# A change to a kernel

A Trainium2 kernel in raw Bass. Each change is traced through the code before it is run; then its result is given, and at the end why.

## The inputs

From the reference program:

~~~python
kernel_name = 'mk_decoder_preln_d1_seqx_r2_029c3d'
~~~

The reference program's inputs, by name, type and shape:

~~~text
x: float32 [4, 1024, 512]
ctx_1024: float32 [4, 1024, 512]
L0_attn_Wqkv: float32 [512, 1536]
L0_attn_bqkv: float32 [1536]
L0_attn_Wout: float32 [512, 512]
L0_attn_bout: float32 [512]
L0_xattn_wq: float32 [512, 512]
L0_xattn_bq: float32 [512]
L0_xattn_wk: float32 [512, 512]
L0_xattn_bk: float32 [512]
L0_xattn_wv: float32 [512, 512]
L0_xattn_bv: float32 [512]
L0_xattn_wo: float32 [512, 512]
L0_xattn_bo: float32 [512]
L0_xattn_pos_bias: float32 [1024, 1024]
L0_xattn_gamma: float32 [512]
L0_xattn_beta: float32 [512]
L0_xattn_w1: float32 [512, 2048]
L0_xattn_b1: float32 [2048]
L0_xattn_w2: float32 [2048, 512]
L0_xattn_b2: float32 [512]
L0_ffn_w1: float32 [2048, 512]
L0_ffn_conv_w: float32 [2048, 1, 3]
L0_ffn_conv_b: float32 [2048]
L0_ffn_w2: float32 [512, 2048]
~~~

## The kernel

This version passes the check below. Parts that the changes do not touch are left out, as marked.

~~~python
import math
from contextlib import ExitStack
import concourse.bass as bass
from concourse import mybir
F32 = mybir.dt.float32
F32R = mybir.dt.float32r
BF16 = mybir.dt.bfloat16
I32 = mybir.dt.int32
ALU = mybir.AluOpType
ACT = mybir.ActivationFunctionType
AX = mybir.AxisListType
P = 128
B, T, D = 4, 1024, 512
HEADS, DH = 16, 32
HID = 2048
N = B * T
KB = D // P
TB = T // P
HALF = 512
HT = HALF // P
# ... lines 21 to 23 left out
    def sb(name, shape, dt=F32):
        return (tiles or ctx).enter_context(nc.sbuf_tensor(f"{stage}_{name}", shape, dt))
# ... lines 26 to 33 left out
    def sem(name):
        semaphores.append(nc.alloc_semaphore(f"{stage}_{name}"))
        return semaphores[-1]
# ... lines 37 to 48 left out
def identity(pool, tile, step):
    pool.memset(tile, 0.0).then_inc(step, 1)
    pool.wait_ge(step, 1)
    pool.affine_select(out=tile, in_=tile, compare_op=ALU.not_equal, fill=1.0, base=0,
                       pattern=[[-1, P]], channel_multiplier=1).then_inc(step, 1)
def rsqrt(dve, var, root, half, square, step, base):
    n = 0
    def done(instruction):
# ... lines 57 to 59 left out
        dve.wait_ge(step, base + n)
    done(dve.tensor_scalar(half, var, EPS, None, ALU.add))
    done(dve.tensor_scalar(root.bitcast(I32), half.bitcast(I32), -0.5, RSQRT_SEED, ALU.mult, ALU.add))
    for _ in range(4):
        done(dve.scalar_tensor_tensor(out=square, in0=root, scalar=-0.5, in1=root, op0=ALU.mult, op1=ALU.mult))
        done(dve.tensor_tensor(square, square, half, ALU.mult))
# ... lines 66 to 72 stand in the diff
    PER_HALF = QF + HT
    ACC, RING = 4, 4
    LATE = QF - 2
    STEPS = 2 * HT + RSQRT_STEPS
    ROUND = 1.5 * 2.0 ** 23
# ... lines 78 to 86 stand in the diff
        w_sum = sb("w_sum", [P, 2])
        w_scale = sb("w_scale", [P, 2])
        ones = sb("ones", [P, P])
# ... lines 90 to 95 stand in the diff
        bias_qk = sb("bias_qk", [P, QF])
        bias_v = sb("bias_v", [P, D])
        x_in = sb("x_in", [P, 2, HT, D])
        normed = sb("normed", [P, 2, HT, D])
        stats = sb("stats", [P, 2, HT, 6])
        moments = sb("moments", [P, 2, HT, 2])
        rstd = sb("rstd", [P, 2, HT])
        nt_half = sb("nt_half", [P, HT])
# ... lines 104 to 115 stand in the diff
        wq_step = sem("wq_step")
        wq_const = sem("wq_const")
        wq_scaled = sem("wq_scaled")
# ... lines 119 to 127 left out
        w_lo_ready = [sem(f"w_lo_ready{c}") for c in range(KB)]
# ... lines 129 to 140 left out
        qk_stored = [sem(f"qk_stored{s}") for s in range(RING)]
# ... lines 142 to 152 left out
        with nc.Block() as block:
            @block.sync
            def _(sp):
                sp.dma_start(x_in[:, 0], x_half[0]).then_inc(x_loaded[0], 16)
                for c in range(KB):
                    sp.dma_start(w_raw[:, c], w_rows[:, c]).then_inc(w_loaded[c], 16)
                sp.dma_start(x_in[:, 1], x_half[1]).then_inc(x_loaded[1], 16)
                def pair(b, last):
                    for h in range(2):
# ... lines 162 to 166 left out
                        for f in range(QF):
                            sp.wait_ge(qk_lo_ready, RING + n * QF + f + 1)
                            sp.dma_start(qk_parts[f // KB, bass.ds(b, 1), f % KB, :, :, h * HALF:(h + 1) * HALF]
                                         .rearrange("a p s t -> p (a s) t"),
                                         qk_out[:, f % RING].bitcast(F32)).then_inc(qk_stored[f % RING], 16)
                        for t in range(HT):
                            sp.wait_ge(acc_read, ACC + n * PER_HALF + QF + t + 1)
                            sp.dma_start(v_rows[bass.ds(b, 1), :, h * HALF + t * P:h * HALF + (t + 1) * P]
# ... lines 175 to 183 stand in the diff
                    sp.wait_ge(v_stored[t], 2 * B * 16)
            @block.gpsimd
            def _(pool):
                with nc.allow_non_contiguous_dma(reason="a small bias vector"):
                    pool.dma_start(bias_raw[:, :], columns(bqkv, 0, 2 * D)).then_inc(bias_loaded, 16)
                pool.dma_start(bias_v[:, :], row(bqkv, 2 * D, D)).then_inc(bias_loaded, 16)
                pool.sem_inc(qk_lo_ready, RING)
                identity(pool, ident[:, :], ident_step)
                for c in (1, 3):
                    pool.wait_ge(w_hi_ready, c + 1)
                    pool.tensor_tensor(w_lo[:, c], w_raw[:, c], w_hi[:, c].bitcast(F32), ALU.subtract).then_inc(w_lo_ready[c], 1)
# ... lines 195 to 197 left out
                pool.tensor_copy(ident16[:, :], ident[:, :]).then_inc(wq_const, 1)
                def load_for_sum(k):
                    m, q = k % 2, k // 2
                    past(pool, wq_summed, k - 1)
                    pool.dma_start(wide(wq_raw, m), wq_source[m][q]).then_inc(wq_loaded[m], 16)
# ... lines 203 to 214 left out
                def pair(b, weights):
                    for h in range(2):
                        n = b * 2 + h
                        for f in range(QF):
                            pool.wait_ge(qk_hi_ready, n * QF + f + 1)
                            pool.tensor_tensor(qk_out[:, f % RING, 1], qk_full[:, f % RING],
                                               qk_out[:, f % RING, 0].bitcast(F32), ALU.subtract)\
                                .then_inc(qk_lo_ready, 1)
                            if weights == "sum" and (h, f) in LOADS:
                                load_for_sum(2 + LOADS.index((h, f)))
                            if weights == "round" and f == 0:
# ... lines 226 to 240 stand in the diff
                def turn(n, h):
                    pe.wait_ge(norm_ready, (n + 1) * HT)
                    for c in range(KB):
                        pe.wait_ge(xlo_ready, n * KB + c + 1)
                        for t in range(HT):
                            last = pe.transpose(turned[:, c % 2, t * P:(t + 1) * P],
                                                normed[:, h, t, c * P:(c + 1) * P], ident[:, :])
# ... lines 248 to 252 left out
                def turn_group(n, m):
                    i = 2 * group_of(n) + m
                    pe.wait_ge(wq_rounded, i + 1)
                    for j in range(2):
                        past(pe, wq_copied, 2 * (i - 1) + j + 1)
                        bank = wq_turned[:, j].bitcast(BF16)
                        for k in range(2 * j, 2 * j + 2):
                            for c in range(4):
                                at = (k % 2) * D + c * P
                                last = pe.transpose(bank[:, at:at + P], wide(wq_int, m)[:, c, k * P:(k + 1) * P], ident16[:, :])
                        last.then_inc(wq_turned_ready, 1)
                def products(n, h, weights):
                    for f in range(PER_HALF):
# ... lines 266 to 271 left out
                        for c in range(KB):
                            if f == 0:
                                pe.wait_ge(w_lo_ready[c], 1)
# ... lines 275 to 299 left out
            def _(act):
# ... lines 301 to 304 left out
                def sum_group(k):
                    m, q = k % 2, k // 2
                    act.wait_ge(wq_loaded[m], (q + 1) * 16)
                    act.activation(wq_raw[:, m], wq_raw[:, m], ACT.Abs, accum_out=w_sums[:, m, q:q + 1]).then_inc(wq_summed, 1)
# ... lines 309 to 318 left out
                def pair(b, last, weights):
                    for h in range(2):
# ... lines 321 to 324 left out
                        for f in range(QF):
# ... lines 326 to 329 left out
                            act.copy(qk_out[:, f % RING, 0], qk_full[:, f % RING]).then_inc(qk_hi_ready, 1)
# ... lines 331 to 337 left out
                def round_w(c):
                    act.wait_ge(w_loaded[c], 16)
                    act.copy(w_hi[:, c], w_raw[:, c]).then_inc(w_hi_ready, 1)
# ... lines 341 to 350 left out
            def _(dve):
                dve.sem_inc(acc_read, ACC)
                dve.sem_inc(xlo_ready, 2)
                def normalise(n, h):
# ... lines 355 to 363 left out
                    for t in range(HT):
                        dve.tensor_scalar(normed[:, h, t], x_in[:, h, t], moments[:, h, t, 0:1],
                                          rstd[:, h, t:t + 1], ALU.subtract, ALU.mult).then_inc(norm_ready, 1)
# ... lines 367 to 373 left out
                def empty(n, f):
                    i = n * PER_HALF + f
                    dve.wait_ge(acc_ready, i + 1)
                    if f < QF:
                        dve.wait_ge(qk_lo_ready, n * QF + f + 1)
                        dve.tensor_scalar(qk_full[:, f % RING], acc[:, f % ACC], SCALE if f < KB else 1.0,
                                          bias_qk[:, f:f + 1], ALU.mult, ALU.add).then_inc(acc_read, 1)
                    else:
                        past(dve, v_stored[f - QF], n * 16)
                        dve.tensor_tensor(v_out[:, f - QF], acc[:, f % ACC], bias_v[:, :], ALU.add).then_inc(acc_read, 1)
                def mean_weights():
# ... lines 385 to 388 left out
                    dve.tensor_scalar(w_mean, w_sum[:, :], 1.0 / (HID * D), FLOOR, ALU.mult, ALU.max).then_inc(wq_step, 2)
                    dve.wait_ge(wq_step, 4)
                    dve.reciprocal(w_scale[:, :], w_mean).then_inc(wq_step, 2)
                    dve.wait_ge(wq_step, 6)
                def round_group(n, m):
                    i = 2 * group_of(n) + m
                    dve.wait_ge(wq_scaled, i + 1)
                    dve.tensor_scalar(wq_raw[:, m], wq_raw[:, m], ROUND + 1, ROUND - 1, ALU.min, ALU.max).then_inc(wq_clipped, 1)
                    dve.wait_ge(wq_clipped, i + 1)
                    past(dve, wq_turned_ready, 2 * (i - 1))
                    dve.tensor_scalar(wq_int[:, m], wq_raw[:, m], -ROUND, None, ALU.add).then_inc(wq_rounded, 1)
# ... lines 400 to 415 left out
                def split_w(c):
                    dve.wait_ge(w_hi_ready, c + 1)
                    dve.tensor_tensor(w_lo[:, c], w_raw[:, c], w_hi[:, c].bitcast(F32), ALU.subtract).then_inc(w_lo_ready[c], 1)
# ... lines 419 to 422 left out
                dve.tensor_scalar(bias_qk[:, 0:KB], bias_raw[:, 0:KB], SCALE, None, ALU.mult).then_inc(bias_ready, 1)
                dve.tensor_copy(bias_qk[:, KB:QF], bias_raw[:, KB:QF]).then_inc(bias_ready, 1)
                dve.wait_ge(bias_ready, 2)
                dve.wait_ge(x_loaded[1], 16)
                normalise(1, 1)
                pair(0, False, False)
# ... lines 429 to 442 stand in the diff
    STACK = 3 * DH
    SPAN = 2 * T - P
    HB = TB // 2
# ... lines 446 to 459 stand in the diff
        den = sb("den", [P, 2, JT, GH])
        rden = sb("rden", [P, JT, GH])
        rden_wide = sb("rden_wide", [P, JT, GH, DH])
        rdenT = sb("rdenT", [P, QG])
        out_full = sb("out_full", [P, QG])
        out_parts = sb("out_parts", [P, 2, QG], F32R)
# ... lines 466 to 475 stand in the diff
        table_ready = sem("table_ready")
        scores_ready = sem("scores_ready")
# ... lines 478 to 493 left out
        q_dram = qk_parts[0].rearrange("b g p s t -> (b g) p s t")
        k_dram = qk_parts[1].rearrange("b g p s t -> (b g) p s t")
# ... lines 496 to 505 left out
        order_of = {half: sum(bank_of[h] == bank_of[half] for h in halves[:m]) for m, half in enumerate(halves)}
# ... lines 507 to 512 left out
        def exists(turn, group, back):
            return not (isinstance(turn, int) and turn * G + group < back)
        def turns(engine, body):
            body(0)
            with engine.Fori(1, TURNS - 1) as turn:
                body(turn)
            body(TURNS - 1)
        def final(turn):
            return isinstance(turn, int) and turn == TURNS - 1
        with nc.Block() as block:
            @block.sync
# ... lines 524 to 536 stand in the diff
                        if not first:
                            sp.wait_ge(pv_step, (turn * G - 1) * TB + c + 1)
                        sp.dma_start(v_in[:, c], v_dram[bass.ds(turn, 1), :, c].rearrange("a p d -> p (a d)"))\
                          .then_inc(v_loaded[c], 16)
                def load_first():
                    sp.wait_ge(wout_step, 2)
                    sp.dma_start(first["x_in"][:, :, :], half_of(x, 0)).then_inc(x_loaded, 16)
                    sp.wait_ge(out_stored, KB * G * 16)
                    for g in range(KB):
                        sp.dma_start(first["o_in"][:, g].bitcast(F32), o_parts[0, g, :, :, 0:HALF]).then_inc(first_loaded, 16)
                turns(sp, body)
                load_first()
                sp.wait_ge(first_loaded, KB * 16)
            @block.gpsimd
# ... lines 551 to 577 stand in the diff
                    pool.wait_ge(out_hi_ready, group + 1)
                    pool.tensor_tensor(out_parts[:, 1], out_full[:, :], out_parts[:, 0].bitcast(F32), ALU.subtract)\
                        .then_inc(out_lo_ready, 1)
                def split_wout():
                    raw = first["x_in"][:, :, :]
                    pool.wait_ge(wout_loaded, 32)
                    pool.tensor_copy(first["w_hi"][:, :, :], raw).then_inc(wout_step, 1)
# ... lines 585 to 591 stand in the diff
                        if exists(turn, qg, 2):
                            low_part(turn, qg)
                turns(pool, body)
                pool.wait_ge(x_loaded, 16)
                for t in range(HT):
                    pool.tensor_tensor(first["x_in"][:, t], first["x_in"][:, t], first["bias"][:, :], ALU.add).then_inc(x_biased, 1)
                low_part(TURNS, 0)
                low_part(TURNS, 1)
                pool.wait_ge(x_biased, HT)
            @block.tensor
            def _(pe):
# ... lines 603 to 616 stand in the diff
                    pe.wait_ge(probs_ready, u + 1)
                    for x in range(2):
                        half = (i % PER_GROUP, x)
                        bank, done = bank_of[half], earlier(turn, i, x)
                        if not (isinstance(done, int) and done == 0):
# ... lines 622 to 624 left out
                        for c in range(HB):
                            k = x * HB + c
                            last = pe.transpose(turned[:, bank, c], probs[:, i % 4, k * P:(k + 1) * P], ident[:, :])
                        last.then_inc(turned_ready[bank], 1)
                def times_v(turn, qg, c):
# ... lines 630 to 637 left out
                    for h in range(GH):
                        rows = slice(h * DH, (h + 1) * DH)
# ... lines 640 to 642 left out
                def turn_den(turn, qg):
                    group = turn * G + qg - 1
                    pe.wait_ge(wide_ready, group + 1)
                    if isinstance(turn, int) and turn == TURNS:
                        pe.wait_ge(copied[den_bank], TURNS * G * per_bank[den_bank])
# ... lines 648 to 674 left out
            def _(act):
# ... lines 676 to 715 left out
                def body(turn):
                    for i in range(UNITS):
                        if not (final(turn) and i + 1 >= UNITS):
                            exp(*shifted(turn, i, 1))
                        if not (isinstance(turn, int) and turn == 0 and i == 0):
# ... lines 721 to 727 left out
                copy(TURNS - 1, UNITS - 1, 0)
                copy(TURNS - 1, UNITS - 1, 1)
                for i in range(PER_GROUP):
                    before(TURNS, i)
                round_out(TURNS, 1)
                store_out(TURNS, 1)
# ... lines 734 to 754 stand in the diff
                    bank = bank_of[i % PER_GROUP, 1]
                    dve.wait_ge(turned_ready[bank], earlier(turn, i, 1) + 1)
                    if i % PER_GROUP == 0 and exists(turn, qg, 2):
# ... lines 758 to 760 left out
                def before(turn, i):
                    qg, k = i // PER_GROUP, i % PER_GROUP
                    if k == 0 and exists(turn, qg, 2):
                        group = turn * G + qg - 2
                        dve.wait_ge(rdenT_ready, group + 1)
                        if not (isinstance(group, int) and group == 0):
                            dve.wait_ge(out_lo_ready, group)
                        dve.wait_ge(pv_step, (group + 1) * TB)
                        dve.tensor_tensor(out_full[:, :], out_acc[:, 0:QG], rdenT[:, :], ALU.mult).then_inc(out_ready, 1)
                    if k == 1 and exists(turn, qg, 1):
# ... lines 771 to 776 left out
                        dve.tensor_copy(rden_wide[:, :, :, :], rden[:, :, :].unsqueeze(3).to_broadcast([P, JT, GH, DH]))\
                            .then_inc(wide_ready, 1)
                def body(turn):
                    for i in range(UNITS):
                        if not (final(turn) and i + 2 >= UNITS):
                            maximum(*shifted(turn, i, 2))
                        if not (isinstance(turn, int) and turn == 0 and i == 0):
# ... lines 784 to 787 left out
                maximum(0, 0)
                maximum(0, 1)
                turns(dve, body)
# ... lines 791 to 797 stand in the diff
    GROUP = 32
    STACK = 3 * GROUP
    assert NH == TB
    with ExitStack() as ctx:
        sb, ps, sem = memory(nc, ctx, "mix_in")
        NAMES = ("out", "k", "v", "q")
        SOURCES = dict(k=wk, v=wv, q=wq)
        w_hi = {m: sb(f"w{m}_hi", [P, KB, D], F32R) for m in NAMES[1:]}
# ... lines 806 to 825 stand in the diff
        e0 = sb("e0", [P, TB])
        far = sb("far", [P, 2, 3, GROUP])
        e0_far = sb("e0_far", [P, STACK])
        ewT_hi = sb("ewT_hi", [P, 2, ADJ * P], F32R)
        ewT_lo = sb("ewT_lo", [P, 2, ADJ * P], F32R)
        e0_stack = sb("e0_stack", [STACK, T], F32R)
        kT = sb("kT", [P, KB, T])
        vT = sb("vT", [P, KB, T])
        w_raw = vT[:, :, :].rearrange("p (i a) (b n) -> p i (a b) n", i=2, n=D)
# ... lines 835 to 838 left out
        o_in = [[first_in["o_in"][:, :, s] for s in range(2)], [eT_hi, eT_lo]]
        x_in = [first_in["x_in"][:, :, :], q_tiles[:, :, :]]
# ... lines 841 to 845 left out
        w_hi_ready, w_lo_ready = sem("w_hi_ready"), sem("w_lo_ready")
# ... lines 847 to 895 left out
        with nc.Block() as block:
            @block.sync
            def _(sp):
# ... lines 899 to 907 left out
                def load_ctx(n):
                    past(sp, emb_ready, n * HT)
                    sp.dma_start(ctx_in[:, :, :], half_of(ctx_rows, n)).then_inc(ctx_loaded, 16)
                def store(n):
                    sp.wait_ge(norm_ready, (n + 1) * HT)
                    sp.dma_start(half_of(x1_rows, n), x1[:, n % 2]).then_inc(x1_stored[n % 2], 16)
                def store_emb(n):
                    for t in range(HT):
                        sp.wait_ge(bo_added, n * HT + t + 1)
                        sp.dma_start(tile_of(emb_rows, n * HT + t), emb_bo[:, t % 2]).then_inc(emb_stored[t % 2], 16)
# ... lines 918 to 922 left out
                def store_band(t):
                    sp.wait_ge(ew_lo_ready, 2 * (t + 1))
                    for i, tile in enumerate((ewT_hi, ewT_lo)):
                        near, cols = near_columns(t)
                        sp.dma_start(ewT_parts[t, :, i, cols], tile[:, t % 2, cols].bitcast(F32)).then_inc(ew_stored[t % 2], 16)
                def load_w(i):
                    past(sp, w_lo_ready, i - 2)
                    sp.dma_start(w_raw[:, i % 2], SOURCES[NAMES[i]].rearrange("(c p) n -> p c n", p=P)).then_inc(w_loaded[i % 2], 16)
# ... lines 931 to 963 left out
                sp.dma_start(e0_rows, e0_stack[:, :].bitcast(F32)).then_inc(e0_stored, 16)
# ... lines 965 to 975 left out
            def _(pool):
# ... lines 977 to 985 left out
                def embed(n):
                    pool.wait_ge(ctx_loaded, (n + 1) * 16)
                    for t in range(HT):
                        i = n * HT + t
                        pool.wait_ge(norm_ready, i + 1)
                        pool.tensor_tensor(emb[:, t], emb[:, t], ctx_in[:, t], ALU.add).then_inc(emb_ready, 1)
                def embed_bo(n):
                    if n == 0:
                        pool.wait_ge(biases_loaded, 4 * 16)
                    for t in range(HT):
                        pool.wait_ge(emb_ready, n * HT + t + 1)
                        past(pool, emb_stored[t % 2], (n * (HT // 2) + t // 2) * 16)
                        pool.tensor_tensor(emb_bo[:, t % 2], emb[:, t], bias_o[:, :], ALU.add).then_inc(bo_added, 1)
                def mask_band(t):
                    near, cols = near_columns(t)
                    pool.wait_ge(band_loaded[t % 2], (t // 2 + 1) * 16)
                    for c, sign in ((0, 1), (2, -1)):
                        side = band[:, t % 2, c * P:(c + 1) * P]
                        if t - 1 + c in near:
                            pool.affine_select(out=side, in_=side, compare_op=ALU.is_gt, fill=0.0, base=0,
                                               pattern=[[sign, P]], channel_multiplier=-sign).then_inc(band_masked, 1)
# ... lines 1007 to 1013 left out
                def step(n, h, more, b):
# ... lines 1015 to 1020 left out
                    if h == 1:
                        for f in range(KB):
                            pool.wait_ge(v_read, n * KB + f + 1)
                            pool.wait_ge(ek_ready, b * KB + f + 1)
                            pool.tensor_tensor(vT[:, f], vT[:, f], kT[:, f], ALU.mult).then_inc(ekv_ready, 1)
# ... lines 1026 to 1031 left out
            def _(pe):
# ... lines 1033 to 1060 left out
                def step(n, h, more, b):
                    hi, lo = lambda c: eT_hi[:, c], lambda c: eT_lo[:, c]
                    pe.wait_ge(elo_ready, 2 + (n + 1) * KB)
                    first = isinstance(n, int) and n == 0
                    if first:
                        pe.wait_ge(w_lo_ready, NAMES.index("k"))
# ... lines 1067 to 1072 left out
                    if first:
                        pe.wait_ge(w_lo_ready, NAMES.index("v"))
# ... lines 1075 to 1077 left out
                    if first:
                        pe.wait_ge(w_lo_ready, NAMES.index("q"))
# ... lines 1080 to 1092 left out
                def turn_band(t):
# ... lines 1094 to 1098 left out
                    pe.transpose(band_turned[0:STACK, ADJ * P:], e0_far[:, :], ident[:, :]).then_inc(band_turned_ready, 1)
# ... lines 1100 to 1104 left out
            def _(act):
                def round_w(i, m):
                    act.wait_ge(w_loaded[i % 2], (i + 1) // 2 * 16)
                    act.copy(w_hi[m][:, :, :], w_raw[:, i % 2]).then_inc(w_hi_ready, 1)
                def round_emb(n, h):
                    for c in range(KB):
                        act.wait_ge(turned_ready, n * KB + c + 1)
                        act.copy(eT_hi[:, c], turned[:, c % 2]).then_inc(ehi_ready, 1)
                def step(n, h, more, b):
                    for tile, bias, ready, read, stored in ((kT, bias_k, k_ready, k_read, ek_stored),
# ... lines 1115 to 1119 left out
                        if n == 0 and tile is vT:
                            act.wait_ge(w_lo_ready, len(NAMES) - 1)
# ... lines 1122 to 1133 left out
                    for t in range(HT):
# ... lines 1135 to 1139 left out
                        act.dma_start(tile_of(expq_rows, i), expq[:, t % 2]).then_inc(expq_stored[t % 2], 16)
# ... lines 1141 to 1153 left out
            def _(dve):
# ... lines 1155 to 1188 left out
                def step(n, h, more, b):
# ... lines 1190 to 1219 left out
                    part = e0_stack[GROUP:2 * GROUP, n * P:(n + 1) * P]
# ... lines 1221 to 1236 left out
def mix_out(nc, ctx, ident, ewT_parts, e0_rows, wo, gamma, beta, emb_rows, expq_rows, ek_cols, ekv_cols, sum_cols, a_rows):
    ADJ = 3
    GROUP = 32
    STACK = 3 * GROUP
    CR = 4
    KINDS = ("den", "num", "out")
    ACC, LAG = 4, 2
    AHEAD = 2
    STEPS = 2 * HT + RSQRT_STEPS
    with ExitStack() as tiles:
        sb, ps, sem = memory(nc, ctx, "mix_out", tiles=tiles)
# ... lines 1248 to 1252 left out
        w_raw = z[:, 0]
# ... lines 1254 to 1282 left out
        setup_step = sem("setup_step")
        setup_done = sem("setup_done")
        w_hi_ready, w_lo_ready = sem("w_hi_ready"), sem("w_lo_ready")
# ... lines 1286 to 1410 left out
        def tensor(pe, next_turn):
# ... lines 1412 to 1451 left out
            def free_bank(b, s, kind):
                at = len(KINDS) * s + KINDS.index(kind)
# ... lines 1454 to 1536 left out
        def vector(dve, next_split, next_weights):
            def split_sums(b):
                for i in range(2):
                    dve.wait_ge(sums_hi, b * 2 + i + 1)
                    part = sums[2 * GROUP:STACK, i]
# ... lines 1542 to 1615 left out
def cross_ffn(nc, ctx, ident, w1, b1, w2, b2, gamma, beta, a_rows, x1_rows, w_mean, x2_rows, xq_parts, x_units, before, a_saved):
# ... lines 1617 to 1620 left out
    RING = 2
# ... lines 1622 to 1628 left out
    with ExitStack() as tiles:
        sb, ps, sem = memory(nc, ctx, "cross_ffn", tiles=tiles)
# ... lines 1631 to 1668 left out
        w_hi_ready, w_lo_ready = sem("w_hi_ready"), sem("w_lo_ready")
# ... lines 1670 to 1982 left out
def quantised_ffn(nc, ctx, ident, w1T_parts, conv_w, conv_b, w2T_parts, w_mean, x2_rows, xq_parts, x_units, out_rows, used, saved):
# ... lines 1984 to 1986 left out
    CR, ACC = 4, 2
# ... lines 1988 to 1991 left out
    SCALE_STEPS = 5
# ... lines 1993 to 1997 left out
    with ExitStack() as tiles:
        sb, ps, sem = memory(nc, ctx, "quantised_ffn", tiles=tiles)
# ... lines 2000 to 2056 left out
        def finish_at(s):
            j, part = product_at(s - 1)
# ... lines 2059 to 2076 left out
        def sync(sp):
            sem, count = saved["x2"]
            sp.wait_ge(sem, UNITS * count)
            for s in range(END):
# ... lines 2081 to 2083 left out
                j, part = product_at(s)
# ... lines 2085 to 2100 left out
        def gpsimd(pool):
            pool.wait_ge(*used["w1"])
# ... lines 2103 to 2108 left out
            pool.wait_ge(*used["w2"])
# ... lines 2110 to 2122 left out
            def set_diag(u):
                pool.wait_ge(scale_step, (u + 1) * SCALE_STEPS)
                past(pool, spread_ready, u)
                pool.tensor_tensor(diag[:, :, :], ident[:, :].unsqueeze(1).to_broadcast([P, HT, P]),
                                   h_scale[:, :].unsqueeze(2).to_broadcast([P, HT, P]), ALU.mult).then_inc(diag_ready, 1)
# ... lines 2128 to 2131 left out
            def scale_block(i):
# ... lines 2133 to 2138 left out
                pool.tensor_tensor(h_scaled[:, i % 2], h[:, u % 2, f], scale_row[:, u % 2], ALU.mult).then_inc(h_scaled_ready, 1)
# ... lines 2140 to 2164 left out
        def tensor(pe):
# ... lines 2166 to 2189 left out
            def w2_product(j, part):
# ... lines 2191 to 2193 left out
                if t == 0:
                    pe.wait_ge(hq_ready, u * HB + 4 * part + 4)
# ... lines 2196 to 2200 left out
            for s in range(END):
                if s < SLOTS:
                    block_product(s)
                j, part = product_at(s)
# ... lines 2205 to 2271 left out
        def vector(dve):
# ... lines 2273 to 2288 left out
            def add_left(i):
# ... lines 2290 to 2293 left out
                dve.scalar_tensor_tensor(out=centre[:, i % 2], in0=y[:, u % 2, i % YR, 0:HALF], scalar=taps[:, f, 0:1], in1=centre[:, i % 2],
                                         op0=ALU.mult, op1=ALU.add).then_inc(left_added, 1)
            def add_right(i):
# ... lines 2297 to 2299 left out
                dve.scalar_tensor_tensor(out=conv[:, i % CR], in0=y[:, u % 2, i % YR, 2:HALF + 2], scalar=taps[:, f, 2:3], in1=centre[:, i % 2],
                                         op0=ALU.mult, op1=ALU.add).then_inc(right_added, 1)
# ... lines 2302 to 2306 left out
            def scales(u):
                base = u * SCALE_STEPS
# ... lines 2309 to 2311 left out
                dve.wait_ge(scale_step, base + 1)
                dve.tensor_scalar(h_max[:, :], h_max[:, :], FLOOR, None, ALU.max).then_inc(scale_step, 1)
                dve.wait_ge(scale_step, base + 2)
                dve.reciprocal(h_inverse[:, :], h_max[:, :]).then_inc(scale_step, 1)
                past(dve, out_done, (u - 2) * HT)
                dve.tensor_scalar(h_unit[:, u % 3], h_max[:, :], w_mean[:, 1:2], 1.0 / LIMIT, ALU.mult, ALU.mult).then_inc(scale_step, 1)
                dve.wait_ge(scale_step, base + 4)
                dve.tensor_scalar(h_scale[:, :], h_inverse[:, :], LIMIT, None, ALU.mult).then_inc(scale_step, 1)
# ... lines 2320 to 2325 left out
            def finish_last(t):
# ... lines 2327 to 2331 left out
                dve.scalar_tensor_tensor(out=out[:, j % 2], in0=last_bank(t), scalar=h_unit[:, LAST % 3, t:t + 1], in1=x2_in[:, j % 4],
                                         op0=ALU.mult, op1=ALU.add).then_inc(out_done, 1)
# ... lines 2334 to 2392 left out
def decoder_layer(nc, x, ctx_1024, attn_Wqkv, attn_bqkv, attn_Wout, attn_bout, wq, bq, wk, bk, wv, bv, wo, bo, pos_bias,
                  gamma, beta, xw1, xb1, xw2, xb2, w1, conv_w, conv_b, w2, out):
    def dram(name, shape, dt=F32):
        return nc.dram_tensor(name, shape, dt, kind="Internal").ap()
    def rows(tensor):
        return tensor.rearrange("b t d -> (b t) d")
    qk_parts = dram("qk_parts", [2, B, KB, P, 2, T])
    v_rows = dram("v_rows", [B, KB, T, P])
    o_parts = dram("o_parts", [B, KB, P, 2, T])
    x1_rows, emb_rows, expq_rows = (dram(name, [N, D]) for name in ("x1_rows", "emb_rows", "expq_rows"))
    ek_cols, ekv_cols = dram("ek_cols", [B, KB, P, T]), dram("ekv_cols", [B, KB, P, T])
    sum_cols = dram("sum_cols", [B, 2, KB, P, TB])
    a_rows, x2_rows = dram("a_rows", [N, D]), dram("x2_rows", [N, D])
    ewT_parts, e0_rows = dram("ewT_parts", [TB, P, 2, 3 * P]), dram("e0_rows", [96, T])
    xq_parts, x_units = dram("xq_parts", [N // P, P, D], BF16), dram("x_units", [N])
    w1T_parts, w2T_parts = dram("w1T_parts", [KB, P, HID], BF16), dram("w2T_parts", [HID // P, P, D], BF16)
# ... lines 2409 to 2421 stand in the diff
                         rows(out))
INPUTS = ["x", "ctx_1024", "L0_attn_Wqkv", "L0_attn_bqkv", "L0_attn_Wout", "L0_attn_bout",
          "L0_xattn_wq", "L0_xattn_bq", "L0_xattn_wk", "L0_xattn_bk", "L0_xattn_wv", "L0_xattn_bv",
# ... lines 2425 to 2427 left out
def kernel(**inputs):
# ... lines 2429 to 2436 left out
    out = nc.dram_tensor("out", [B, T, D], F32, kind="ExternalOutput").ap()
# ... lines 2438 to 2440 left out
~~~

## The check

Each version is built for the chip and then run in the instruction-level simulator with its race detector on. The run must end, and the outputs must be finite and agree with the reference within bounds. A version can fail by a data race, a semaphore race, a deadlock, NaN or inf, wrong values, a read of memory that it has not written, or a refusal by the build. The simulator fills memory that was never written with NaN and refuses most reads of bytes that still belong to an earlier tile. The race detector takes semaphore waits and drains, with what follows from them, as order. Queue order serves between TensorE's matmuls and transposes, except in the row-tile case below; on another engine it does not order a compute instruction's write after an earlier compute instruction's read, whatever the distance. It also counts as data races, when nothing orders them, two engines on one PSUM bank and 32-partition quadrant, reads included; two matmuls from different row tiles of one tiling mode into one bank and quadrant; and two Pool instructions in which different Q7 cores both read or both write the same 16 partitions, the cores being counted from each operand's start partition. A wait on an engine's compute instruction covers its earlier compute instructions. Most reads of SBUF or PSUM bytes last written under another tensor's name are refused, padding included.

## Change 1, to the kernel above

~~~diff
--- before.py
+++ after.py
@@ -66,7 +66,7 @@
         done(dve.scalar_tensor_tensor(out=root, in0=square, scalar=1.5, in1=root, op0=ALU.add, op1=ALU.mult))
     return n
 RSQRT_STEPS = 14
-def project_qkv(nc, ident, x, Wqkv, bqkv, ffn_w1, ffn_w2, qk_parts, v_rows, w1T_parts, w2T_parts, w_mean):
+def project_qkv(nc, ident, x, Wqkv, bqkv, ffn_w1, ffn_w2, qk_parts, v_rows, w1T_parts, w2T_parts, w_mean, stacks, tables, slopes):
     SCALE = DH ** -0.5
     W3 = 3 * D
     QF = 2 * KB
@@ -78,9 +78,9 @@
     FLOOR = 1e-5
     WC = HID
     FIRST_GROUP = 2
+    SLOPE = 2.0 ** -(2.0 ** -(math.log2(HEADS) - 3))
     with ExitStack() as ctx:
         sb, ps, sem = memory(nc, ctx, "qkv")
-        wq_raw = sb("wq_raw", [P, 2, WC])
         wq_int = sb("wq_int", [P, 2, WC], BF16)
         wq_T = sb("wq_T", [P, 2, WC], BF16)
         w_sums = sb("w_sums", [P, 2, 4])
@@ -90,6 +90,7 @@
         ident16 = sb("ident16", [P, P], BF16)
         round_up = sb("round_up", [P, 1])
         w_raw = sb("w_raw", [P, KB, W3])
+        wq_raw = w_raw[:, :, :].rearrange("p c n -> p (c n)")[:, 0:2 * WC].rearrange("p (m n) -> p m n", m=2)
         w_hi = sb("w_hi", [P, KB, W3], F32R)
         w_lo = sb("w_lo", [P, KB, W3], F32R)
         bias_raw = sb("bias_raw", [P, QF])
@@ -104,12 +105,17 @@
         nt_square = sb("nt_square", [P, HT])
         xT_hi = sb("xT_hi", [P, 2, KB, HALF], F32R)
         xT_lo = sb("xT_lo", [P, 2, KB, HALF], F32R)
-        qk_full = sb("qk_full", [P, RING, HALF])
+        qk_full = w_raw[:, :, :].rearrange("p c n -> p (c n)")[:, 2 * WC:].rearrange("p (r t) -> p r t", r=RING)
         qk_out = sb("qk_out", [P, RING, 2, HALF], F32R)
         v_out = sb("v_out", [P, HT, D])
         turned = ps("turned", [P, 2, HALF])
         acc = ps("acc", [P, ACC, HALF])
         wq_turned = ps("wq_turned", [P, 2, HALF])
+        first_heads = sem("first_heads")
+        slopes_set, offsets_ready = sem("slopes_set"), sem("offsets_ready")
+        distance_ready, first_table = sem("distance_ready"), sem("first_table")
+        distance = tables[:, 0]
+        offsets = distance.bitcast(I32)
         wq_loaded = [sem(f"wq_loaded{m}") for m in range(2)]
         wq_summed = sem("wq_summed")
         wq_total = sem("wq_total")
@@ -175,9 +181,18 @@
                                          .rearrange("a g p d -> p (a g) d"),
                                          v_out[:, t].rearrange("p (g d) -> p g d", g=KB))\
                               .then_inc(v_stored[t], 16)
+                def load_heads():
+                    for s in range(RING):
+                        sp.wait_ge(qk_stored[s], 2 * (QF // RING) * 16)
+                    for place, (i, h, order) in enumerate(((0, 0, (0, 1, 0)), (1, 0, (0, 0, 1)), (1, 1, (0, 0, 1)))):
+                        for r, part in enumerate(order):
+                            sp.dma_start(stacks[r * DH:(r + 1) * DH, place].bitcast(F32),
+                                         qk_parts[i, 0, 0, h * DH:(h + 1) * DH, part]).then_inc(first_heads, 16)
                 with sp.Fori(0, B - 1) as b:
                     pair(b, False)
+                load_heads()
                 pair(B - 1, True)
+                sp.wait_ge(first_heads, 9 * 16)
                 for s in range(RING):
                     sp.wait_ge(qk_stored[s], 2 * B * (QF // RING) * 16)
                 for t in range(HT):
@@ -226,15 +241,27 @@
                                 load_group(n)
                         if weights == "round":
                             store_group(n)
+                for c in (0, 2):
+                    pool.wait_ge(w_lo_ready[c], 1)
                 for k in range(2):
                     load_for_sum(k)
                 pair(0, "sum")
                 pool.wait_ge(wq_summed, 8)
                 for b in range(1, B - 1):
                     pair(b, "round")
+                pool.iota(offsets, pattern=[[1, 2 * T - P]], base=P - T, channel_multiplier=-1).then_inc(offsets_ready, 1)
+                for h in range(HEADS):
+                    pool.memset(slopes[:, h // 4, h % 4:h % 4 + 1], SLOPE ** h).then_inc(slopes_set, 1)
+                pool.wait_ge(slopes_set, HEADS)
+                for b in range(1, B):
+                    pool.tensor_copy(slopes[:, b * (HEADS // 4):(b + 1) * (HEADS // 4)], slopes[:, 0:HEADS // 4]).then_inc(slopes_set, 1)
                 pair(B - 1, None)
+                pool.wait_ge(distance_ready, 1)
+                pool.wait_ge(slopes_set, HEADS + B - 1)
+                pool.tensor_tensor(tables[:, 1], distance, slopes[:, 0, 0:1].to_broadcast([P, 2 * T - P]), ALU.mult).then_inc(first_table, 1)
                 for m in range(2):
                     pool.wait_ge(wq_stored[m], 4 * 16)
+                pool.wait_ge(first_table, 1)
             @block.tensor
             def _(pe):
                 pe.wait_ge(ident_step, 2)
@@ -429,14 +456,15 @@
                 mean_weights()
                 for b in range(1, B - 1):
                     pair(b, False, True)
+                dve.wait_ge(offsets_ready, 1)
+                dve.scalar_tensor_tensor(out=distance, in0=offsets, scalar=-1.0, in1=offsets, op0=ALU.mult, op1=ALU.min).then_inc(distance_ready, 1)
                 pair(B - 1, True, False)
-def attend(nc, ident, qk_parts, v_rows, o_parts, x, Wout, bout, first):
+def attend(nc, ident, qk_parts, v_rows, o_parts, x, Wout, bout, first, stacks, tables, slopes):
     GH = P // DH
     QG = 2 * P
     JT = QG // P
     G = T // QG
     NG = HEADS // GH
-    SLOPE = 2.0 ** -(2.0 ** -(math.log2(HEADS) - 3))
     PER_GROUP = GH * JT
     UNITS = G * PER_GROUP
     TURNS = B * HEADS // GH
@@ -446,14 +474,15 @@
     BIG = 3.0e38
     with ExitStack() as ctx:
         sb, ps, sem = memory(nc, ctx, "attend")
-        q_stack = sb("q_stack", [STACK, GH, T], F32R)
-        k_stack = sb("k_stack", [STACK, GH, T], F32R)
+        q_late = sb("q_late", [STACK, GH - 1, T], F32R)
+        k_late = sb("k_late", [STACK, GH - 2, T], F32R)
+        q_stack = [stacks[0:STACK, 0]] + [q_late[:, h] for h in range(GH - 1)]
+        k_stack = [stacks[0:STACK, 1 + h] for h in range(2)] + [k_late[:, h] for h in range(GH - 2)]
         v_in = sb("v_in", [P, TB, P])
-        neg_distance = sb("neg_distance", [P, SPAN])
-        offsets = neg_distance.bitcast(I32)
-        slopes = sb("slopes", [P, TURNS, GH])
+        neg_distance = tables[:, 0]
         slope_now = sb("slope_now", [P, GH])
-        bias_table = sb("bias_table", [P, GH, SPAN])
+        table_late = sb("table_late", [P, GH - 1, SPAN])
+        bias_table = [tables[:, 1]] + [table_late[:, h] for h in range(GH - 1)]
         neg_max = sb("neg_max", [P, 4])
         probs = sb("probs", [P, 4, T])
         probsT = sb("probsT", [P, 2, TB, GH, QG])
@@ -466,10 +495,7 @@
         scores = ps("scores", [P, 2, T])
         turned = ps("turned", [P, 3, HB, P])
         out_acc = ps("out_acc", [P, 2 * QG])
-        setup_step = sem("setup_step")
         wait_taken = sem("wait_taken")
-        offsets_ready = sem("offsets_ready")
-        distance_ready = sem("distance_ready")
         qk_loaded = [sem(f"qk_loaded{h}") for h in range(GH)]
         v_loaded = [sem(f"v_loaded{c}") for c in range(TB)]
         slope_ready = sem("slope_ready")
@@ -524,13 +550,13 @@
             def _(sp):
                 def body(turn):
                     first = isinstance(turn, int) and turn == 0
-                    for h in range(GH):
+                    for h in range(1 if first else 0, GH):
                         if not first:
                             sp.wait_ge(scores_ready, turn * UNITS - PER_GROUP + JT * (h + 1))
                         rows = slice(h * DH, (h + 1) * DH)
-                        for stack, dram, order in ((k_stack, k_dram, (0, 0, 1)), (q_stack, q_dram, (0, 1, 0))):
+                        for stack, dram, order in ((k_stack, k_dram, (0, 0, 1)), (q_stack, q_dram, (0, 1, 0)))[first and h == 1:]:
                             for r, s in enumerate(order):
-                                sp.dma_start(stack[r * DH:(r + 1) * DH, h].bitcast(F32),
+                                sp.dma_start(stack[h][r * DH:(r + 1) * DH].bitcast(F32),
                                              dram[bass.ds(turn, 1), rows, s].rearrange("a p t -> p (a t)"))\
                                   .then_inc(qk_loaded[h], 16)
                     for c in range(TB):
@@ -551,27 +577,19 @@
             def _(pool):
                 pool.dma_start(first["x_in"][:, :, :], Wout.rearrange("(c p) n -> p c n", p=P)).then_inc(wout_loaded, 16)
                 pool.dma_start(first["bias"][:, :], row(bout, 0, D)).then_inc(wout_loaded, 16)
-                pool.iota(offsets[:, :], pattern=[[1, SPAN]], base=P - T, channel_multiplier=-1).then_inc(offsets_ready, 1)
-                for h in range(HEADS):
-                    pool.memset(slopes[:, h // GH, h % GH:h % GH + 1], SLOPE ** h).then_inc(setup_step, 1)
-                pool.wait_ge(setup_step, HEADS)
-                for b in range(1, B):
-                    pool.tensor_copy(slopes[:, b * NG:(b + 1) * NG], slopes[:, 0:NG]).then_inc(setup_step, 1)
-                pool.wait_ge(setup_step, HEADS + B - 1)
-                pool.wait_ge(distance_ready, 1)
-                def tables(turn):
+                def make_tables(turn):
                     first = isinstance(turn, int) and turn == 0
                     if not first:
-                        pool.wait_ge(table_ready, turn * GH)
+                        pool.wait_ge(table_ready, turn * GH - 1)
                         pool.sem_inc(wait_taken, 1)
                     pool.tensor_copy(slope_now[:, :], slopes[:, bass.ds(turn, 1)].rearrange("p a h -> p (a h)"))\
                         .then_inc(slope_ready, 1)
-                    for h in range(GH):
+                    for h in range(1 if first else 0, GH):
                         if not first:
                             pool.wait_ge(max_ready, turn * UNITS - PER_GROUP + JT * (h + 1))
-                        if h == 0:
+                        if h == (1 if first else 0):
                             pool.wait_ge(slope_ready, turn + 1)
-                        pool.tensor_tensor(bias_table[:, h], neg_distance[:, :], slope_now[:, h:h + 1].to_broadcast([P, SPAN]),
+                        pool.tensor_tensor(bias_table[h], neg_distance, slope_now[:, h:h + 1].to_broadcast([P, SPAN]),
                                            ALU.mult).then_inc(table_ready, 1)
                 def low_part(turn, qg):
                     group = turn * G + qg - 2
@@ -585,7 +603,7 @@
                     pool.wait_ge(wout_step, 1)
                     pool.tensor_tensor(first["w_lo"][:, :, :], raw, first["w_hi"][:, :, :].bitcast(F32), ALU.subtract).then_inc(wout_step, 1)
                 def body(turn):
-                    tables(turn)
+                    make_tables(turn)
                     if isinstance(turn, int) and turn == 0:
                         split_wout()
                     for qg in range(G):
@@ -603,14 +621,14 @@
                 def score(turn, i):
                     qg, h, j = split(i)
                     u = turn * UNITS + i
-                    if qg == 0 and j == 0:
-                        pe.wait_ge(qk_loaded[h], (turn + 1) * 6 * 16)
+                    if qg == 0 and j == 0 and not (h == 0 and isinstance(turn, int) and turn == 0):
+                        pe.wait_ge(qk_loaded[h], (turn * 6 + (0, 3, 6, 6)[h]) * 16)
                     if not (isinstance(u, int) and u < 2):
                         pe.wait_ge(max_ready, u - 1)
                     queries = slice(qg * QG + j * P, qg * QG + (j + 1) * P)
                     for k in range(T // HALF):
-                        last = pe.matmul(scores[:, i % 2, k * HALF:(k + 1) * HALF], q_stack[:, h, queries],
-                                         k_stack[:, h, k * HALF:(k + 1) * HALF], start=True, stop=True)
+                        last = pe.matmul(scores[:, i % 2, k * HALF:(k + 1) * HALF], q_stack[h][:, queries],
+                                         k_stack[h][:, k * HALF:(k + 1) * HALF], start=True, stop=True)
                     last.then_inc(scores_ready, 1)
                 def turn_probs(turn, i):
                     u = turn * UNITS + i
@@ -734,21 +752,18 @@
                 act.wait_ge(out_stored, TURNS * G * 16)
             @block.vector
             def _(dve):
-                dve.wait_ge(offsets_ready, 1)
-                dve.scalar_tensor_tensor(out=neg_distance[:, :], in0=offsets[:, :], scalar=-1.0, in1=offsets[:, :],
-                                         op0=ALU.mult, op1=ALU.min).then_inc(distance_ready, 1)
                 def maximum(turn, i):
                     qg, h, j = split(i)
                     u = turn * UNITS + i
-                    if qg == 0 and j == 0:
-                        dve.wait_ge(table_ready, turn * GH + h + 1)
+                    if qg == 0 and j == 0 and not (isinstance(turn, int) and turn * GH + h == 0):
+                        dve.wait_ge(table_ready, turn * GH + h)
                     if not (isinstance(u, int) and u < 4):
                         t, k = shifted(turn, i, -4)
                         dve.wait_ge(turned_ready[bank_of[k % PER_GROUP, 1]], earlier(t, k, 1) + 1)
                     dve.wait_ge(scores_ready, u + 1)
                     dve.sem_inc(wait_taken, 1)
                     at = T - P - (qg * QG + j * P)
-                    dve.tensor_tensor_reduce(probs[:, i % 4], scores[:, i % 2], bias_table[:, h, at:at + T], -1.0, BIG,
+                    dve.tensor_tensor_reduce(probs[:, i % 4], scores[:, i % 2], bias_table[h][:, at:at + T], -1.0, BIG,
                                              ALU.add, ALU.min, neg_max[:, i % 4:i % 4 + 1]).then_inc(max_ready, 1)
                 def copy(turn, i):
                     qg, h, j = split(i)
@@ -791,7 +806,7 @@
                 for i in range(PER_GROUP):
                     before(TURNS, i)
                 before(TURNS, PER_GROUP)
-def mix_in(nc, ident, x, ctx_rows, o_parts, first_in, wq, bq, wk, bk, wv, bv, bo, x1_rows, emb_rows, expq_rows, ek_cols, ekv_cols, sum_cols, pos_bias, ewT_parts, e0_rows):
+def mix_in(nc, ident, x, ctx_rows, o_parts, first_in, stacks, tables, wq, bq, wk, bk, wv, bv, bo, x1_rows, emb_rows, expq_rows, ek_cols, ekv_cols, sum_cols, pos_bias, ewT_parts, e0_rows):
     STEPS = 2 * HT + RSQRT_STEPS
     NH = 2 * B
     ADJ = 3
@@ -806,20 +821,21 @@
         w_lo = {m: sb(f"w{m}_lo", [P, KB, D], F32R) for m in NAMES[1:]}
         w_hi["out"], w_lo["out"] = first_in["w_hi"], first_in["w_lo"]
         bias_out = first_in["bias"]
-        bias_o = sb("bias_o", [P, D])
+        bias_o = tables[:, 1, (HT + 2) * D - (2 * T - P):(HT + 3) * D - (2 * T - P)]
         bias_q = sb("bias_q", [P, D])
         bias_k = sb("bias_k", [P, KB])
         bias_v = sb("bias_v", [P, KB])
-        ctx_in = sb("ctx_in", [P, HT, D])
+        free = tables[:, :, :].rearrange("p a n -> p (a n)")
+        ctx_in = free[:, 0:HT * D].rearrange("p (t d) -> p t d", d=D)
         x1 = sb("x1", [P, 2, HT, D])
         emb = sb("emb", [P, HT, D])
-        emb_bo = sb("emb_bo", [P, 2, D])
+        emb_bo = free[:, HT * D:(HT + 2) * D].rearrange("p (t d) -> p t d", d=D)
         stats = sb("stats", [P, HT, 6])
         moments = sb("moments", [P, HT, 2])
         rstd = sb("rstd", [P, HT])
         nt_half = sb("nt_half", [P, HT])
         nt_square = sb("nt_square", [P, HT])
-        eT_hi = sb("eT_hi", [P, KB, HALF], F32R)
+        eT_hi = stacks[:, 0:2].rearrange("p a (c t) -> p (a c) t", t=HALF)
         eT_lo = sb("eT_lo", [P, KB, HALF], F32R)
         band = sb("band", [P, 2, ADJ * P])
         band_max = sb("band_max", [P, TB])
@@ -2409,13 +2425,17 @@
     with ExitStack() as ctx:
         ident = ctx.enter_context(nc.sbuf_tensor("ident", [P, P], F32))
         w_mean = ctx.enter_context(nc.sbuf_tensor("w_mean", [P, 2], F32))[:, :]
-        project_qkv(nc, ident, x, attn_Wqkv, attn_bqkv, w1, w2, qk_parts, v_rows, w1T_parts, w2T_parts, w_mean)
         with ExitStack() as carried:
             sb, _, _ = memory(nc, carried, "carried", own=False)
+            stacks = sb("stacks", [P, 3, T], F32R)
+            tables = sb("tables", [P, 2, 2 * T - P])
+            slopes = sb("slopes", [P, B * (HEADS // 4), 4])
+            project_qkv(nc, ident, x, attn_Wqkv, attn_bqkv, w1, w2, qk_parts, v_rows, w1T_parts, w2T_parts, w_mean,
+                        stacks, tables, slopes)
             first = dict(w_hi=sb("wout_hi", [P, KB, D], F32R), w_lo=sb("wout_lo", [P, KB, D], F32R),
                          o_in=sb("o_in", [P, KB, 2, HALF], F32R), x_in=sb("x_in", [P, HT, D]), bias=sb("bias_out", [P, D]))
-            attend(nc, ident, qk_parts, v_rows, o_parts, rows(x), attn_Wout, attn_bout, first)
-            mix_in(nc, ident, rows(x), rows(ctx_1024), o_parts, first, wq, bq, wk, bk, wv, bv, bo,
+            attend(nc, ident, qk_parts, v_rows, o_parts, rows(x), attn_Wout, attn_bout, first, stacks, tables, slopes)
+            mix_in(nc, ident, rows(x), rows(ctx_1024), o_parts, first, stacks, tables, wq, bq, wk, bk, wv, bv, bo,
                    x1_rows, emb_rows, expq_rows, ek_cols, ekv_cols, sum_cols, pos_bias, ewT_parts, e0_rows)
         mix_out_and_ffns(nc, ident, ewT_parts, e0_rows, wo, gamma, beta, emb_rows, expq_rows, ek_cols, ekv_cols, sum_cols, a_rows,
                          xw1, xb1, xw2, xb2, gamma, beta, x1_rows, w_mean, x2_rows, xq_parts, x_units, w1T_parts, conv_w, conv_b, w2T_parts,
~~~

### Trace

1. Hunks in order.
   - `project_qkv` takes `stacks, tables, slopes`; `SLOPE` moves in.
   - `wq_raw` becomes words 0..4095 of `w_raw`, and `qk_full` words 4096..6143.
   - New semaphores: `first_heads`, `slopes_set`, `offsets_ready`, `distance_ready`, `first_table`.
   - SP gains `load_heads` (9 DMAs into `stacks`).
   - Pool gains waits on `w_lo_ready[0]` and `[2]`, then iota, slopes and the head 0 table. DVE gains the distance op.
   - `attend`: late stacks and tables become lists, and the counts of `qk_loaded` and `table_ready` change.
   - `mix_in`: `bias_o`, `ctx_in`, `emb_bo` lie in `tables`, and `eT_hi` in `stacks`.
   - The caller allocates the carried tensors before `project_qkv`.

2. Geometry of `w_raw`: KB*W3 = 4*1536 = 6144 words. Chunks: 0 = 0..1535, 1 = 1536..3071, 2 = 3072..4607, 3 = 4608..6143. `wq_raw` m=0 is 0..2047 (chunks 0, 1) and m=1 is 2048..4095 (chunks 1, 2). `qk_full` has 2048 words, which equals RING*HALF: slot 0 in chunk 2, slots 1..3 in chunk 3. The views do not overlap each other and keep the name `w_raw`.

3. Can DVE write `qk_full` while chunks 2 and 3 are still read? `empty` has `dve.wait_ge(acc_ready, i + 1)`. Within the first product, ahead of its `acc_ready` increment, PE does `pe.wait_ge(w_lo_ready[c], 1)` for every c. Those increments follow the subtractions, which follow the ACT copies through `w_hi_ready`. All reads of the chunks precede the first `qk_full` write.

4. Can the first `load_for_sum` overwrite `w_raw` under a reader? For k = 0 and 1, `past(pool, wq_summed, k - 1)` asks for nothing positive. DVE reads chunks 0 and 2, and the new waits cover those. The ACT reads of chunks 0..2 precede DVE's `split_w(2)`, behind `w_hi_ready` 3. Pool itself reads chunk 1: `pool.tensor_tensor(w_lo[:, c], w_raw[:, c], ...)` with c = 1, incrementing `w_lo_ready[1]`. No printed Pool line waits on `w_lo_ready[1]`.
   The DMA for k=0 writes words 0..2047, so 1536..2047 of chunk 1. The DMA for k=1 writes 2048..3071 of it.

5. Could something else order them? Pool's later `wait_ge(w_hi_ready, 4)` concerns ACT. `w_lo_ready[0]` and `[2]` come from DVE, whose `split_w` waits only on ACT. The subtraction for c = 3 and the `ident16` copy follow on Pool with no printed wait on their own increments.
   The Trainium skill (GPSIMD Engine Reference) states that consecutive Pool instructions are no barrier among the Q7 cores, and that completion gates only what waits on the semaphore. Descriptors come from a pair of cores. The check likewise does not let Pool's queue order serve a write after an earlier compute instruction's read. Lines 195 to 197 are left out; a wait there on a later Pool compute instruction's increment would cover the read, and none is visible.

6. `load_heads`: each batch stores 2 halves * 2 per slot = 4 DMAs per slot, so 64. The wait is 2*2*16 = 64, after three batches have been issued. The printed lines do not include the `qk_out` reuse waits (326 to 329), so serial stores per slot cannot be checked there. Orders match: q uses (0,1,0), k uses (0,0,1). Nine increments of 16 match `first_heads` 144.

7. Distance and table. Pool's iota precedes `pair(B - 1, None)`, and DVE waits on it before its own last pair. Pool waits on `distance_ready` only after that pair: no cycle. `slopes_set` reaches 16, then 19, and both values are waited on. `tables[:, 1]` gets slope 1 for head 0, as `SLOPE ** 0`. All operands are SBUF, legal for Pool.

8. `qk_loaded`: turn 0 adds 0, 3, 6, 6 for heads 0..3, since `[first and h==1:]` drops k for head 1. Turn t, head 1 waits for 6t+3; head 3 for 6t+6. These match. For the middle turn 7, head 0 waits for 42, its seven loads of six.

9. `table_ready`: turn 0 makes 3 and later turns 4. Head h of turn t is increment 4t+h: turn 1 head 0 is 4, and the last turn 15 head 3 is 63. Pool's reuse wait is 4t-1, all earlier tables. The `slope_ready` wait moves to h = 1 on turn 0 only. No mismatch.

10. `mix_in` views: `ctx_in` 0..2047, `emb_bo` 2048..3071, `bias_o` 1152..1663 of plane 1, which is flat 3072..3583. The total of 3840 holds them, disjoint. `eT_hi` is 2*1024 words, equal to 4*512.

11. Space in `project_qkv`, bytes per partition.
   - Weights 73728, `wq_int` and `wq_T` 16384, `x_in` and `normed` 32768, xT pair 32768.
   - `qk_out` 16384, `v_out` 8192, `bias_v` 2048.
   - `ident`, `ones`, `ident16` 1280; carried 12288+15360+256 = 27904.

   Sum 211456. The small tensors, each padded to 32 bytes, add about 576, giving 212032 against about 208 KiB. It fits narrowly. `mix_in` grows by 27904 - 22528 = 5376; its total cannot be formed, since `q_tiles` and others are left out.

12. Weighing. The counters and views hold. The strongest finding is step 4: Pool's read of chunk 1 and the Pool-issued DMA into the same bytes have no printed wait between them, and the explicit list `(0, 2)` omits Pool's own chunk. It is met early, before the first pair. The unseen lines 195 to 197 and the `mix_in` space remain uncertain. The forecast is a data race on `w_raw`.

Verdict before the run: it fails with a data race (chance of passing: 39 in 100).

### Result

The version failed with a data race.

~~~text
RaceCondition: Single-core race (core 0)
WRITE(qkv_w_raw) without proper synchronization with prior op READ(qkv_w_raw) which is Pool instruction #10, but this WRITE is only synchronized with Pool instructions through #9. The current op is SDMA packets on SWDGE queue 0 (qPoolDynamic) engines 0,1,2,3,4,5,6,7,8,9,10,11,12,13,14,15 (#2 on engine 0).
Prior Instruction I-370 :  PL TensorTensor wait:S[qkv_w_hi_ready]>=2 out=[dt.float32r@qkv_w_lo_set+1536:[[6144, 128], [1, 1536]]] in=[dt.float32@qkv_w_raw_set+1536:[[6144, 128], [1, 1536]], dt.float32@qkv_w_hi_set+1536:[[6144, 128], [1, 1536]]] op=AluOpType.subtract  update:S[qkv_w_lo_ready1]++1
Current Instruction I-379 :  PL DMACopy wait:S[qkv_w_lo_ready2]>=1 out=[dt.float32@qkv_w_raw_set:[[6144, 128], [512, 4], [1, 512]]] in=[dt.float32@L0_ffn_w1_set:[[512, 128], [65536, 4], [1, 512]]] queue=qPoolDynamic mode=Copy oob_is_err=True cce_op=AluOpType.bypass single_packet=False ant_dge_precooked=False  update:S[qkv_wq_loaded0]+=16
~~~

## Trying a fix

Step 4 found this fault. The message's Pool instruction #10, I-370, is the chunk 1 subtraction reading from word 1536; I-379 is the first `load_for_sum` DMA, ordered only through #9. `for c in (0, 2):` needs 1 as well.

~~~diff
--- before.py
+++ after.py
@@ -242,5 +242,5 @@
                         if weights == "round":
                             store_group(n)
-                for c in (0, 2):
+                for c in range(3):
                     pool.wait_ge(w_lo_ready[c], 1)
                 for k in range(2):
~~~

The waits now cover every subtraction that reads words 0..4095, where both first loads land. Chunk 3 lies outside them, and its reuse as `qk_full` is ordered by PE's wait on `w_lo_ready[3]` and then `acc_ready`. The new wait counts an increment issued earlier on Pool, so no cycle arises, and no space is added. The risk is a later fault hidden by this early race, in left-out lines or in the reused `stacks` and `tables`. Chance of passing: 83 in 100.

The patched version passed the check.

The run confirms that the wait on `w_lo_ready[1]` removes the race and that no further fault shows in the build or the simulator; the patched version was not run on a chip. The patch cures the fault and keeps the whole change. The missing order between Pool's chunk 1 subtraction and the first load, which it supplies, was the fault itself.

## Why change 1 failed

The deciding rule is the check's: queue order on Pool does not order a write after an earlier compute instruction's read. Before the change, `wq_raw` was a tensor of its own, so the load touched no byte of `w_raw` and needed no wait on Pool's read.

The Trainium skill's GPSIMD Engine Reference says that completion does not hold back the next Pool instruction, and its DMA page has a pair of Q7 cores generate the descriptors; what a chip does with this pair is not shown.

The trace in hindsight. The forecast was right, by the right cause. Steps 4 and 5 decided it, and both hold. Steps 5 and 6 leaned on left-out lines (195 to 197 and 326 to 329). The message settles that nothing in 195 to 197 protects the read. The recounts agree, among them 211456 bytes in step 11 and 5376 bytes of growth in `mix_in`. The patched version passes the check, so the doubts over `mix_in` space and over the `qk_out` stores raise no failure in the build or the simulator.

To carry over. When a buffer becomes a view of another tensor that several engines read, list every reader of the overlapped bytes, including the engine that issues the overwriting DMA, and find what orders each read before that DMA: a wait on the read itself or on a later compute instruction of its engine, an explicit drain of that engine, or a chain of waits that leads back to one of these.
